# A change to a kernel

A Trainium2 kernel in Tile. Each change is traced through the code before it is run; then its result is given, and at the end why.

## The inputs

The reference program's inputs, by name, type and shape:

~~~text
x: float32 [8, 100, 512]
ctx_1024: float32 [8, 722, 512]
mask_BxS2_bk0: bool [8, 722]
g_xattn: float32 [2]
g_ffn: float32 [2]
L0_xattn_ln_x_g: float32 [512]
L0_xattn_ln_x_b: float32 [512]
L0_xattn_ln_l_g: float32 [512]
L0_xattn_ln_l_b: float32 [512]
L0_xattn_Wq: float32 [512, 1024]
L0_xattn_Wkv: float32 [512, 2048]
L0_xattn_Wout: float32 [1024, 512]
L0_xattn_ln_o_g: float32 [512]
L0_xattn_ln_o_b: float32 [512]
L0_ffn_router_w: float32 [512, 4]
L0_ffn_router_b: float32 [4]
L0_ffn_w1: float32 [4, 512, 2048]
L0_ffn_w3: float32 [4, 512, 2048]
L0_ffn_w2: float32 [4, 2048, 512]
L1_xattn_Wq: float32 [512, 512]
L1_xattn_bq: float32 [512]
L1_xattn_Wk: float32 [512, 512]
L1_xattn_bk: float32 [512]
L1_xattn_Wv: float32 [512, 512]
L1_xattn_bv: float32 [512]
L1_xattn_Wo: float32 [512, 512]
L1_xattn_bo: float32 [512]
L1_ffn_Wg: float32 [8, 512]
L1_ffn_W1: float32 [8, 1024, 512]
L1_ffn_W2: float32 [8, 1024, 512]
L1_ffn_W3: float32 [8, 512, 1024]
~~~

## The kernel

This version passes the check below. Parts that the changes do not touch are left out, as marked.

~~~python
from contextlib import ExitStack
import concourse.bass as bass
import concourse.tile as tile
from concourse import mybir
from concourse._compat import with_exitstack
from concourse.masks import make_identity
FP = mybir.dt.float32
U8 = mybir.dt.uint8
I32 = mybir.dt.int32
AF = mybir.ActivationFunctionType
ALU = mybir.AluOpType
AX = mybir.AxisListType
PSUM = bass.MemoryType.PSUM
P = 128
B = 8
S = 100
D = 512
KC = D // P
NT = B * S
HALF = NT // 2
CTX = 722
KEYS = CTX + S
# ... lines 23 to 25 left out
H1, D1 = 16, 32
STRIDE = 16
M1 = CTX // STRIDE
# ... lines 29 to 33 left out
FEW = P
FK = S + FEW
PAIRS = B // 2
WHOLE = 2 * P
EARLY0, EARLY1 = 6, 5
SLOTS0 = (2, 0, 4, (2 * NT - WHOLE + E0 * (WHOLE - 1)) // WHOLE)
SLOTS1 = (2, 4, 3, (2 * NT - 2 * EARLY1 * S // E1 + E1 * (WHOLE - 1)) // WHOLE)
LEAD = 2 * P
FMAX = 3.4028234663852886e38
CT = [(t * P, min(P, CTX - t * P)) for t in range((CTX + P - 1) // P)]
KT_ = [(t * P, min(P, KEYS - t * P)) for t in range((KEYS + P - 1) // P)]
NKT = len(KT_)
V_XG, V_XB, V_LG, V_LB, V_BQ, V_BK, V_BV = range(7)
R_OG, R_OB, R_BO = range(3)
@with_exitstack
def flamingo_gated(
# ... lines 50 to 53 left out
    ctx_heads: bass.AP,
# ... lines 55 to 75 left out
):
    nc = tc.nc
    const = ctx.enter_context(tc.tile_pool(name="const", bufs=1))
    state = ctx.enter_context(tc.tile_pool(name="state", bufs=1))
    small = ctx.enter_context(tc.tile_pool(name="small", bufs=4))
    dram = ctx.enter_context(tc.tile_pool(name="dram", bufs=1, space=bass.MemoryType.DRAM))
    ident = const.tile([P, P], FP, name="ident")
    make_identity(nc, ident)
    neg_half = const.tile([P, 8], FP, name="neg_half")
    nc.gpsimd.memset(neg_half, -0.5)
    keep = ctx.enter_context(tc.tile_pool(name="keep", bufs=1))
    k1T = keep.tile([P, H1 // 4, B * M1], FP, name="k1T")
    v1T = keep.tile([P, H1 // 4, B * M1], FP, name="v1T")
    lg0 = state.tile([S, B, E0], FP, name="lg0")
    outp = tc.alloc_tile_pool(name="a_out", bufs=1, side="right")
    wpool = tc.alloc_tile_pool(name="a_w", bufs=1)
    prep = tc.alloc_tile_pool(name="p_w", bufs=1, side="right")
    m8 = prep.tile([PAIRS, 2 * CTX], U8, name="m8")
    nc.sync.dma_start(m8, mask.rearrange("(i j) t -> i (j t)", j=2))
    xs = [state.tile([S, D], FP, tag=f"x{b}", name=f"x{b}") for b in range(B)]
    def load_x(*bs):
        for b in bs:
            nc.sync.dma_start(xs[b], x[b])
    load_x(0, 1)
    vp = const.tile([P, 7, KC], FP, name="vp")
    nc.sync.dma_start(vp, vecs_p)
# ... lines 102 to 106 left out
    wq = wpool.tile([P, KC, IN0], FP, name="wq")
    wo = outp.tile([P, IN0 // P, D], FP, name="wo")
    oT0 = outp.tile([P, IN0 // P, 2 * S], FP, name="oT0")
    wq_r = wq0.rearrange("(kc p) n -> p kc n", p=P)
    for i in range(4):
        cut = bass.ts(i, IN0 // 4)
        nc.sync.dma_start(wq[:, :, cut], wq_r[:, :, cut])
    def row(i, name, pool=const):
        t = pool.tile([S, D], FP, name=name)
# ... lines 116 to 118 left out
    bo, load_bo = row(R_BO, "bo")
# ... lines 120 to 122 left out
    def load_kv0(pool, bufs):
        wkv_r = wkv0.rearrange("(kc p) n -> p kc n", p=P)
        tiles = []
        for i in range(4):
            t = pool.tile([P, KC, 512], FP, tag=("wk", "wv")[i // 2], name="wkv", bufs=bufs)
# ... lines 128 to 142 left out
    def fold_gates():
        for v in (og, ob):
            nc.gpsimd.tensor_scalar(v, v, t_attn[0][:S], None, ALU.mult)
        nc.gpsimd.tensor_scalar(bo, bo, t_attn[1][:S], None, ALU.mult)
# ... lines 147 to 149 left out
    nc.gpsimd.affine_select(
        below, ones, pattern=[[1, P]], compare_op=ALU.is_gt, fill=0.0, base=0,
# ... lines 152 to 170 left out
    xnd = dram.tile([LEAD + NT, D], FP, name="xnd")
    xr = dram.tile([LEAD + NT, D], FP, name="xr")
    blank = const.tile([P, P], FP, name="blank")
    nc.vector.memset(blank, 0.0)
    def load_blank():
        for t in (xnd, xr, out):
            nc.sync.dma_start(
                t[:LEAD].rearrange("(p a) (k n) -> p (a k) n", p=P, n=P),
                blank.unsqueeze(1).to_broadcast([P, LEAD // P * KC, P]),
# ... lines 180 to 189 left out
    nc.gpsimd.memset(again, 1.0)
    nc.gpsimd.memset(again[:, :, 0:1], 0.0)
    def stats(src, n, mv, i):
        st = small.tile([P, 6], FP, tag="st", name="st", bufs=8)
        nc.vector.bn_stats(st[:n], src)
        nc.vector.bn_aggr(mv[:n, i, :], st[:n])
# ... lines 196 to 202 stand in the diff
        )
    lane = wpool.tile([P, 1], FP, name="lane")
    nc.gpsimd.iota(
        lane, pattern=[[0, 1]], base=0, channel_multiplier=1,
        allow_small_or_imprecise_dtypes=True,
    )
    cum = wpool.tile([PAIRS, 2 * CTX], FP, name="cum")
    most = wpool.tile([1, 1], I32, name="most")
# ... lines 211 to 219 stand in the diff
        )
        top = prep.tile([1, 1], FP, name="top")
        nc.vector.tensor_reduce(top, pm[:, :PAIRS], AX.X, ALU.max)
        nc.vector.tensor_copy(most, top)
    prep.release()
    few = nc.values_load(most, min_val=0, max_val=2 * CTX)
    def project_out(b, ps, tag, work, y_tag="y", y_bufs=1):
        oT = oT0[:, :, bass.ts(b % 2, S)]
        py = ps.tile([P, 512], FP, tag=tag, name="py")
# ... lines 229 to 236 left out
        mv = small.tile([P, 1, 2], FP, tag="mv", name="mv", bufs=6)
        stats(py[:S], S, mv, 0)
        rstd(mv, S, 0)
        y = work.tile([S, D], FP, tag=y_tag, name=f"y{b}", bufs=y_bufs)
# ... lines 241 to 243 left out
        nc.gpsimd.tensor_tensor(xs[b], xs[b], ob, ALU.add)
        nc.vector.scalar_tensor_tensor(
            xs[b], y, mv[:S, 0, 1:2], xs[b], ALU.mult, ALU.add
        )
    def route(b, ps, tag, work, w, lg, acc, copy, queue):
        mv = small.tile([P, 1, 2], FP, tag="mv", name="mv", bufs=6)
        stats(xs[b], S, mv, 0)
        rstd(mv, S, 0)
        xn = work.tile([S, D], FP, tag="xn", name=f"xn{b}", bufs=1)
        normalize(xn, xs[b], mv, S, 0)
        queue.dma_start(xnd[token_rows(b), :], xn)
        queue.dma_start(acc[token_rows(b), :], xs[b])
        pt = ps.tile([P, 512], FP, tag=tag, name="pt_r")
        for kc in range(KC):
            nc.tensor.transpose(
                pt[:, bass.ts(kc, S)], xn[:, bass.ts(kc, P)], ident[:S, :S]
            )
        xT = work.tile([P, KC * S], FP, tag="xTb", name=f"xTb{b}", bufs=1)
        copy(xT, pt[:, : KC * S])
        e = lg.shape[2]
        def logits():
            pl = pt[:S, KC * S : KC * S + e]
# ... lines 266 to 271 left out
    def over(t, e):
        return t.unsqueeze(2).to_broadcast([*t.shape, e])
# ... lines 274 to 290 left out
    def gates_0(new, lg):
        b = lg.shape[1]
        p = new("gp", [S, b, E0])
        nc.vector.tensor_tensor(p, lg, rb.unsqueeze(1).to_broadcast([S, b, E0]), ALU.add)
# ... lines 295 to 315 left out
    def pieces_of(flat):
        at = 0
        def new(name, shape):
# ... lines 319 to 326 left out
            elif len(shape) == 4:
# ... lines 328 to 330 left out
    class First:
# ... lines 332 to 337 left out
        def find(self, space, ps, tag):
            new = pieces_of(space)
# ... lines 340 to 343 left out
            yield
# ... lines 345 to 356 left out
            yield
# ... lines 358 to 366 left out
            yield
            mine = new("mine", [S, 4, E, b])
            v.tensor_tensor(
                mine, q[:S],
                one[:S, 0].unsqueeze(1).unsqueeze(3).to_broadcast([S, 4, E, b]), ALU.mult,
# ... lines 372 to 380 left out
            what = new("what", [S, b, 2])
            v.tensor_copy(what[:, :, 0], tokens[:S, :b])
            v.tensor_scalar_mul(what[:, :, 1], p4[:, 3], self.t_gate[:S])
            yield
            place = new("place", [S, b, WHOLE])
            v.tensor_tensor(
# ... lines 387 to 392 stand in the diff
                    nc.tensor.matmul(
                        pe[:, bass.ts(t, 2)], place[:, k, bass.ts(t, P)], what[:, k],
                        start=(k == 0), stop=(k == b - 1),
                    )
            yield
            both = new("both", [P, 2, 2])
# ... lines 399 to 406 left out
    first0 = First(E0, EARLY0, lg0, gates_0, t_ffn[0])
    first1 = First(E1, EARLY1, lg1, gates_1, t_ffn[1])
    def keys_values_1(weights, load, ps, tag):
        state_ = {}
        def step(c, kc):
            if (c, kc) == (0, 0):
                state_["w"] = weights()
            if kc == 0:
                state_["p"] = [ps.tile([P, 512], FP, tag=tag, name="pkv1") for _ in range(2)]
            ch = load(c, kc)
            for w, p in zip(state_["w"], state_["p"]):
                for r in range(4):
# ... lines 419 to 425 stand in the diff
                    )
            if kc == KC - 1:
                for t, p, v in zip((k1T, v1T), state_["p"], (V_BK, V_BV)):
                    nc.scalar.activation(
                        t[:, c, :], p[:, : B * M1], AF.Identity, bias=vp[:, v, c : c + 1]
                    )
# ... lines 432 to 443 stand in the diff
    def attend_to_all():
        ph = ExitStack()
        ld = ph.enter_context(tc.tile_pool(name="a_ld", bufs=3))
        kvp = ph.enter_context(tc.tile_pool(name="a_kv", bufs=1))
        work = ph.enter_context(tc.tile_pool(name="a_work", bufs=2))
        ps_mm = ph.enter_context(tc.tile_pool(name="a_mm", bufs=3, space=PSUM))
        ps_s = ph.enter_context(tc.tile_pool(name="a_s", bufs=1, space=PSUM))
        ps_t = ph.enter_context(tc.tile_pool(name="a_t", bufs=2, space=PSUM))
        ps_o = ph.enter_context(tc.tile_pool(name="a_o", bufs=1, space=PSUM))
        def prepare(b):
            kvT = kvp.tile([P, KC, KEYS], FP, tag="kvT", name=f"kvT{b}")
            m8 = ld.tile([S, CTX], U8, tag="m8", name=f"m8_{b}", bufs=2)
            nc.sync.dma_start(m8, mask[b].partition_broadcast(S))
            bias = work.tile([S, KEYS], FP, tag="bias", name=f"bias{b}")
            nc.gpsimd.tensor_scalar(bias[:, :CTX], m8, BIG, -BIG, ALU.mult, ALU.add)
            nc.gpsimd.memset(bias[:, CTX:], 0.0)
            for g0 in (0, 4):
                group = CT[g0 : g0 + 4]
                base = group[0][0]
                width = sum(n for _, n in group)
                xns = []
                for i, (t0, n) in enumerate(group):
                    ct = ld.tile([P, D], FP, tag="ct", name=f"ct{b}_{g0 + i}", bufs=4)
                    nc.sync.dma_start(ct[:n], ctx_in[b, t0 : t0 + n, :])
                    mv = small.tile([P, 1, 2], FP, tag="mv", name="mv", bufs=6)
                    stats(ct[:n], n, mv, 0)
                    rstd(mv, n, 0)
                    normalize(ct[:n], ct[:n], mv, n, 0)
                    xns.append(ct)
                for kc in range(KC):
                    pt = ps_mm.tile([P, 512], FP, tag="mm", name="pt_c")
                    for ct, (t0, n) in zip(xns, group):
                        nc.tensor.transpose(
                            pt[:, t0 - base : t0 - base + n],
                            ct[:n, bass.ts(kc, P)],
                            ident[:n, :n],
                        )
                    nc.scalar.activation(
                        kvT[:, kc, base : base + width],
                        pt[:, :width],
                        AF.Identity,
                        bias=vp[:, V_XB, kc : kc + 1],
                        scale=vp[:, V_XG, kc : kc + 1],
                    )
            la = ld.tile([S, D], FP, tag="la", name=f"la{b}", bufs=1)
            mv = small.tile([P, 1, 2], FP, tag="mv", name="mv", bufs=6)
            stats(xs[b], S, mv, 0)
            rstd(mv, S, 0)
            normalize(la, xs[b], mv, S, 0)
            mv = small.tile([P, 1, 2], FP, tag="mv", name="mv", bufs=6)
            stats(la, S, mv, 0)
            rstd(mv, S, 0)
            normalize(la, la, mv, S, 0)
            pt = ps_mm.tile([P, 512], FP, tag="mm", name="pt_l")
            for kc in range(KC):
                nc.tensor.transpose(
                    pt[:, bass.ts(kc, S)], la[:, bass.ts(kc, P)], ident[:S, :S]
                )
            for kc in range(KC):
                nc.vector.tensor_scalar(
                    kvT[:, kc, CTX:],
                    pt[:, bass.ts(kc, S)],
                    vp[:, V_LG, kc : kc + 1],
                    vp[:, V_LB, kc : kc + 1],
# ... lines 508 to 511 left out
            for g in range(2):
                pq = ps_mm.tile([P, 512], FP, tag="mm", name="pq")
                for j in range(4):
                    c = 4 * g + j
                    for kc in range(KC):
                        nc.tensor.matmul(
                            pq[:, bass.ts(j, S)],
                            wq[:, kc, bass.ts(c, P)],
                            kvT[:, kc, CTX:],
# ... lines 521 to 528 left out
            return kvT, bias, qT
        def project_k(b, kvT, c):
            kT = work.tile([P, KEYS], FP, tag="kT", name=f"kT{b}_{c}", bufs=2)
            for hf in range(2):
                pk = ps_mm.tile([P, 512], FP, tag="mm", name="pk")
                for kc in range(KC):
                    nc.tensor.matmul(
                        pk[:, :KH],
                        wk[c // 4][:, kc, bass.ts(c % 4, P)],
                        kvT[:, kc, bass.ts(hf, KH)],
# ... lines 539 to 543 left out
        def project_v(b, kvT, hf):
            v = kvp.tile([P, NKT, 512], FP, tag="v", name=f"v{b}_{hf}", bufs=2)
            for t, (k0, n) in enumerate(KT_):
                pv = ps_mm.tile([P, 512], FP, tag="mm", name="pv")
                for kc in range(KC):
                    nc.tensor.matmul(
                        pv[:n],
                        kvT[:, kc, k0 : k0 + n],
                        wv[hf][:, kc, :],
# ... lines 553 to 560 left out
        def softmax(h, qT, kT, bias, sums):
# ... lines 562 to 573 left out
            nc.vector.tensor_tensor_reduce(
                out=pr.rearrange("p (f k) -> p f k", f=2),
                in0=ps[:S, :, :KH],
                in1=bias.rearrange("p (f k) -> p f k", f=2),
                scale=-1.0,
# ... lines 579 to 583 left out
            nc.scalar.activation(
                pr, pr, AF.Exp, bias=nmax, scale=-1.0, accum_out=sums[:, h : h + 1]
            )
            return pr
        def weigh(h, pr, v, po):
            prT = work.tile([P, NKT, S], FP, tag="prT", name="prT")
            for t0, t1 in ((0, 4), (4, NKT)):
                pt = ps_t.tile([P, 512], FP, tag="t", name="ps_t")
                for t in range(t0, t1):
                    k0, n = KT_[t]
                    nc.tensor.transpose(
                        pt[:n, bass.ts(t - t0, S)], pr[:, k0 : k0 + n], ident[:S, :S]
                    )
                full = sum(KT_[t][1] == P for t in range(t0, t1))
                nc.vector.tensor_copy(
                    prT[:, t0 : t0 + full, :].rearrange("p t s -> p (t s)"),
                    pt[:, : full * S],
                )
                if t0 + full < t1:
                    n = KT_[t0 + full][1]
                    nc.scalar.copy(
                        prT[:n, t0 + full, :], pt[:n, bass.ts(full, S)]
                    )
            for t, (_, n) in enumerate(KT_):
# ... lines 608 to 614 left out
        def finish_half(b, hf, po, sums, oT):
            rs = small.tile([S, 8], FP, tag="rs", name="rs")
            nc.vector.reciprocal(rs, sums[:, bass.ts(hf, 8)])
            o = work.tile([S, 512], FP, tag="o", name=f"o{b}_{hf}")
            nc.vector.tensor_tensor(
                o.rearrange("p (h d) -> p h d", d=D0),
                po[:S].rearrange("p (h d) -> p h d", d=D0),
                rs.unsqueeze(2).to_broadcast([S, 8, D0]),
                ALU.mult,
            )
            pt = ps_t.tile([P, 512], FP, tag="t", name="ps_ot")
            for j in range(4):
                nc.tensor.transpose(
                    pt[:, bass.ts(j, S)], o[:, bass.ts(j, P)], ident[:S, :S]
                )
            nc.scalar.copy(
                oT[:, 4 * hf : 4 * hf + 4, :],
                pt[:, : 4 * S].rearrange("p (c s) -> p c s", s=S),
            )
        wk, wv = load_kv0(kvp, 2)
# ... lines 635 to 637 left out
        for b in range(B):
            kvT, bias, qT = ready
            sums = work.tile([S, H0], FP, tag="sums", name=f"sums{b}")
            oT = oT0[:, :, bass.ts(b % 2, S)]
            kT = project_k(b, kvT, 0)
            v = project_v(b, kvT, 0)
            for hf in range(2):
                po = ps_o.tile([P, 512], FP, tag="o", name=f"po{b}_{hf}")
                last = None
                for h in range(8 * hf, 8 * hf + 8):
                    pr = softmax(h, qT, kT, bias, sums)
                    if h % 2 and h + 1 < H0:
                        kT = project_k(b, kvT, h // 2 + 1)
                    if last is not None:
                        weigh(*last, v, po)
                    last = (h, pr)
                if hf == 0:
                    v_next = project_v(b, kvT, 1)
                elif b + 1 < B:
# ... lines 657 to 661 left out
            if b < EARLY0:
                project_out(b, ps_mm, "mm", work, "o", 2)
                route(b, ps_mm, "mm", work, rw, lg0, xr, nc.vector.tensor_copy, nc.gpsimd)()
        space = kvp.tile([P, NKT, 512], FP, tag="v", name="space", bufs=2)
        for _ in first0.find(space.rearrange("p t n -> p (t n)"), ps_mm, "mm"):
            pass
        for _, step in keys_values_1(
            lambda: [
# ... lines 670 to 678 stand in the diff
        ph.close()
    def attend_to_few():
        ph = ExitStack()
        ld = ph.enter_context(tc.tile_pool(name="f_ld", bufs=2))
        kvp = ph.enter_context(tc.tile_pool(name="f_kv", bufs=2))
        work = ph.enter_context(tc.tile_pool(name="f_work", bufs=2))
        ps_s = ph.enter_context(tc.tile_pool(name="f_s", bufs=1, space=PSUM))
        index = kvp.tile([P, PAIRS], I32, name="index", bufs=1)
        counts = kvp.tile([P, PAIRS, 2], FP, name="counts", bufs=1)
        idx = kvp.tile([P, PAIRS, 4], FP, name="idx", bufs=1)
        quarter = CTX // 2
        def find(i):
            for k in range(4):
                pc = ps_mm.tile([P, 512], FP, tag="mm", name="pc")
                nc.tensor.matmul(
                    pc[:, :quarter],
                    ident[:PAIRS, i : i + 1].to_broadcast([PAIRS, P]),
                    cum[:, bass.ts(k, quarter)],
                    start=True,
                    stop=True,
                )
                le = work.tile([P, quarter], FP, tag="cT", name="le")
                nc.vector.tensor_scalar(
                    le, pc[:, :quarter], lane, None, ALU.is_le, ALU.add,
                    accum_out=idx[:, i, k : k + 1],
                )
                if k % 2:
                    nc.scalar.copy(
                        counts[:, i, k // 2 : k // 2 + 1], pc[:, quarter - 1 : quarter]
                    )
            at = small.tile([P, 1], FP, tag="at", name="at")
            nc.vector.tensor_reduce(at, idx[:, i], AX.X, ALU.add)
            nc.vector.tensor_scalar(
                index[:, i : i + 1], at, float(2 * CTX - 1), float(i * 2 * CTX),
                ALU.min, ALU.add,
            )
        class Pair:
            def __init__(self, i):
                self.i = i
                self.bs = (2 * i, 2 * i + 1)
                n = S + FK
                flat = kvp.tile([P, KC * n + FEW], FP, tag="kvT", name=f"kvT{i}", bufs=1)
                self.kvT = flat[:, : KC * n].rearrange("p (k n) -> p k n", n=n)
                self.lats = [
                    flat[:, k * n : k * n + 2 * FK].rearrange("p (j k) -> p j k", j=2)[:, :, :S]
                    for k in range(KC)
                ]
# ... lines 726 to 731 stand in the diff
                    out_offset=None,
                    in_=ctx_in.rearrange("b t d -> (b t) d"),
# ... lines 734 to 749 stand in the diff
                    stats(xs[b], S, mv, j)
                rstd(mv, S, 0, 2)
                for j, b in enumerate(self.bs):
                    la = ld.tile([S, D], FP, tag=f"la{j}", name=f"la{b}", bufs=1)
                    normalize(la, xs[b], mv, S, j)
                    self.las.append(la)
                mv = small.tile([P, 2, 2], FP, tag="mv2", name="mv2", bufs=4)
                for j, la in enumerate(self.las):
                    stats(la, S, mv, j)
# ... lines 759 to 764 stand in the diff
                normalize(self.ct, self.ct, mv, P, 0)
                self.bias = []
                for j in range(2):
                    bias = work.tile([S, FK], FP, tag=f"bias{j}", name=f"bias{i}_{j}")
                    lat = bias[:, :S] if j == 0 else bias[:, FEW:]
                    own = bias[:, S:] if j == 0 else bias[:, :FEW]
                    nc.gpsimd.memset(lat, 0.0)
                    nc.gpsimd.tensor_scalar(
                        own, lanes[:S, :FEW], counts[:S, i, j : j + 1], -BIG,
                        ALU.is_ge, ALU.mult,
                    )
                    self.bias.append(bias)
                other = work.tile([S, FEW], FP, tag="cT", name=f"other{i}")
                nc.gpsimd.tensor_scalar(
                    other, lanes[:S, :FEW], counts[:S, i, 0:1], -BIG, ALU.is_lt, ALU.mult,
                )
# ... lines 781 to 805 stand in the diff
                    for kc in range(KC):
                        nc.tensor.matmul(
                            pq[:, bass.ts(i, 2 * S)].rearrange("p (j s) -> p j s", j=2),
                            wq[:, kc, bass.ts(c0 + i, P)],
                            self.lats[kc],
                            start=(kc == 0),
# ... lines 812 to 818 left out
            def keys(self, c):
                pk = ps_mm.tile([P, 512], FP, tag="mm", name="pk_f")
                for kc in range(KC):
                    nc.tensor.matmul(
                        pk[:, : S + FK],
                        wk[c // 4][:, kc, bass.ts(c % 4, P)],
                        self.kvT[:, kc],
# ... lines 826 to 828 left out
                nc.scalar.copy(self.kT[:, c], pk[:, : S + FK])
            def values(self, t, hf):
                k0, n = ((0, S), (S, FEW), (FK, S))[t]
                pv = ps_mm.tile([P, 512], FP, tag="mm", name="pv_f")
                for kc in range(KC):
                    nc.tensor.matmul(
                        pv[:n],
                        self.kvT[:, kc, k0 : k0 + n],
                        wv[hf][:, kc, :],
# ... lines 838 to 841 left out
        def softmax(p, c):
            ps = ps_s.tile([P, 2, 512], FP, tag="s", name="ps_sf")
            for j in range(2):
                for r in range(2):
                    rows = bass.ts(r, D0)
                    nc.tensor.matmul(
                        ps[:S, r, bass.ts(j, FK)],
                        p.qT[rows, c, j, :],
                        p.kT[rows, c, bass.ds(j * S, FK)],
# ... lines 851 to 853 left out
            pr = work.tile([S, 2, 2, FK], FP, tag="pr", name="pr_f")
            sm = small.tile([S, 2, 2], FP, tag="smf", name="sm_f")
            for j in range(2):
                for r in range(2):
                    nmax = small.tile([S, 1], FP, tag="nmaxf", name="nmax", bufs=8)
                    nc.vector.tensor_tensor_reduce(
                        out=pr[:, r, j],
                        in0=ps[:S, r, bass.ts(j, FK)],
                        in1=p.bias[j],
                        scale=-1.0,
# ... lines 864 to 868 left out
                    nc.scalar.activation(
                        pr[:, r, j], pr[:, r, j], AF.Exp, bias=nmax, scale=-1.0,
# ... lines 871 to 873 left out
            nc.vector.tensor_tensor(
                pr, pr, sm.unsqueeze(3).to_broadcast([S, 2, 2, FK]), ALU.mult
            )
            return c, pr
        def weigh(p, c, pr, po):
            pl = ps_t.tile([P, 512], FP, tag="tl", name="ps_tl")
            pc = ps_t.tile([P, 512], FP, tag="tc", name="ps_tc")
            for r in range(2):
                for j in range(2):
                    lat = pr[:, r, j, :S] if j == 0 else pr[:, r, j, FEW:]
                    nc.tensor.transpose(
                        pl[:S, bass.ts(2 * r + j, S)], lat, ident[:S, :S]
                    )
            for r in range(2):
                for j in range(2):
                    own = pr[:, r, j, S:] if j == 0 else pr[:, r, j, :FEW]
                    nc.tensor.transpose(
                        pc[:, bass.ts(2 * r + j, S)], own, ident[:S, :S]
# ... lines 892 to 912 left out
                        start=False,
                        stop=True,
                        skip_group_check=True,
                    )
        ps_mm = ph.enter_context(tc.tile_pool(name="f_mm", bufs=3, space=PSUM))
        ps_t = ph.enter_context(tc.tile_pool(name="f_t", bufs=1, space=PSUM))
# ... lines 919 to 927 stand in the diff
                find(1)
        fold_gates()
        kv1 = keys_values_1(
            lambda: [
# ... lines 932 to 938 stand in the diff
        for i in range(PAIRS):
            fill = before
            following = None
            if i + 1 < PAIRS:
# ... lines 943 to 958 stand in the diff
            done = cost = 0
            last = po = None
            n = IN0 // P
            def finish(c, pr):
                nonlocal po
                if c % 2 == 0:
                    po = ps_o.tile([P, 512], FP, tag="o", name="po_f")
                weigh(pair, c, pr, po)
# ... lines 967 to 970 left out
            for c in range(n):
                now = softmax(pair, c)
                while done < len(fill) and cost < whole * (c + 1) / n:
                    cost += fill[done][0]
                    fill[done][1]()
                    done += 1
                if last is not None:
# ... lines 978 to 980 left out
            before = [
                (6.9, lambda b=b: project_out(b, ps_mm, "mm", work)) for b in pair.bs
            ]
            routes = [
                (1.6, lambda b=b: route(b, ps_mm, "mm", work, rw, lg0, xr, nc.vector.tensor_copy, nc.gpsimd)()) for b in pair.bs
            ]
            pair = following
# ... lines 988 to 996 left out
    def weight(tag, src, bufs=2):
        t = wts.tile([P, 4, 512], FP, tag=tag, name=tag, bufs=bufs)
        if len(src.shape) == 3:
            nc.sync.dma_start(t, src.rearrange("o (c p) n -> p (o c) n", p=P))
        else:
            nc.sync.dma_start(t, src.rearrange("(c p) n -> p c n", p=P))
        return t
    def dispatch(E, slots, first, wk_, ps_pool):
        n192, n128, _, n256 = slots
# ... lines 1006 to 1011 left out
        yield
# ... lines 1013 to 1032 left out
        yield
        def vec(name, k=1):
            return wk_.tile([P, k, E], FP, tag=name, name=name)
        def halved(dst, src, bits, name):
            i = wk_.tile(list(src.shape), I32, tag=name, name=name)
            v.tensor_copy(i, src)
            v.tensor_scalar(i, i, bits, None, ALU.logical_shift_right)
            v.tensor_copy(dst, i)
# ... lines 1041 to 1055 left out
        def running(k, src):
            v.tensor_tensor_scan(ends[:, k], src, zeros[:, :E], 0.0, ALU.add, ALU.add)
# ... lines 1058 to 1064 left out
        yield
# ... lines 1066 to 1085 left out
        yield
# ... lines 1087 to 1089 left out
        v.tensor_tensor(
            row, upto[:S].rearrange("p e b -> p b e"),
            first.taken[:S].unsqueeze(1).to_broadcast([S, B, E]), ALU.subtract,
# ... lines 1093 to 1101 left out
        yield
        hl = wk_.tile([S, 2, 2, B], FP, tag="hl", name="hl")
        for k in range(2):
            t = wk_.tile([S, 2, B, E], FP, tag="pick", name="pick")
            v.tensor_tensor(
                t, s12, at2[:, k].unsqueeze(1).to_broadcast([S, 2, B, E]), ALU.mult
# ... lines 1108 to 1112 left out
        yield
        def wide(t, n):
            return t.rearrange("p c b -> p (c b)").unsqueeze(2).to_broadcast([S, 2 * B, n])
        of = wk_.tile([S, 2 * B, 2, n], FP, tag="of", name="of")
        v.tensor_tensor(
            of[:, :, 0], wide(hl[:, 0], n),
            lanes[:S, :n].unsqueeze(1).to_broadcast([S, 2 * B, n]), ALU.is_equal,
        )
        v.tensor_tensor(of[:, :, 1], of[:, :, 0], wide(g, n), ALU.mult)
        v.tensor_tensor(
            of[:, :, 0], of[:, :, 0],
            tokens[:S].unsqueeze(2).to_broadcast([S, 2 * B, n]), ALU.mult,
# ... lines 1125 to 1127 left out
        group = D // P
        for h in range(2 * B // group):
            place = wk_.tile([S, group, P], FP, tag="xn", name="place")
            v.tensor_tensor(
                place, at3[:, bass.ts(h, group)],
                lanes[:S, :P].unsqueeze(1).to_broadcast([S, group, P]), ALU.is_equal,
# ... lines 1134 to 1142 left out
            if h % 2:
                yield
        m = n192 + n128 + n256
        plan = wk_.tile([1, m + 1], FP, tag="plan", name="plan")
        k0 = 0
# ... lines 1148 to 1171 left out
    class Mixture:
# ... lines 1173 to 1185 left out
        def fetch(self, rows, k0, T, upto=B):
            xts = []
            for k in range(k0, k0 + (T + P - 1) // P):
                xt = ein.tile([P, D], FP, tag="xt", name="xt", bufs=4)
                nc.gpsimd.indirect_dma_start(
                    out=xt,
                    out_offset=None,
                    in_=xnd[: LEAD + upto * S],
                    in_offset=bass.IndirectOffsetOnAxis(ap=rows[:, k : k + 1], axis=0),
                )
                xts.append(xt)
            return xts
        def begin_rows(self):
            self.xts = self.fetch(self.first.rows, 0, WHOLE, self.first.early)
# ... lines 1200 to 1202 left out
        def run(self, before, late, ahead, pace):
# ... lines 1204 to 1208 left out
            ps = ph.enter_context(tc.tile_pool(name="e_ps", bufs=2, space=PSUM))
# ... lines 1210 to 1212 left out
            def transposed(xts):
                xT = ein.tile([P, KC, WHOLE], FP, tag="xTs", name="xTs", bufs=2)
                for t, xt in enumerate(xts):
                    pt = ps.tile([P, 512], FP, tag="m", name="pt_s")
                    for kc in range(KC):
                        nc.tensor.transpose(
                            pt[:, bass.ts(kc, P)], xt[:, bass.ts(kc, P)], ident
                        )
                    nc.vector.tensor_copy(
                        xT[:, :, bass.ts(t, P)], pt.rearrange("p (k s) -> p k s", s=P)
                    )
                return xT
            def slot(e, w0, T, xT, rows, gate, k0, step, before_last):
                cuts = [(t, min(P, T - t)) for t in range(0, T, P)]
                pys = [ps.tile([P, 512], FP, tag="y", name="py_e") for _ in cuts]
# ... lines 1228 to 1238 left out
                for fg in range(F // FG):
                    w1, w3, w2 = w0 if fg == 0 and w0 else self.weights(e, fg)
                    hT = hid.tile([P, FG // P, WHOLE], FP, tag="hT", name="hT")
                    for i in range(FG // P):
# ... lines 1243 to 1259 left out
                        step()
                    if last is not None:
                        down(*last)
                    last = (fg, hT, w2)
                following = before_last()
                down(*last)
                earlier = None
                for i, ((c, n), py) in enumerate(zip(cuts, pys)):
                    k = k0 + i
                    y = wk_.tile([P, D], FP, tag="ye", name="ye")
# ... lines 1270 to 1279 left out
                    if earlier is not None:
                        tc.declare_no_dep(
                            add.ins, earlier.ins, reason="rows of one slot are different"
                        )
                    earlier = add
                return following
            rest = {}
            def steps():
                yield from before(ps, dw)
                logits = []
                for b in late:
# ... lines 1291 to 1295 left out
                    yield
                for step in logits:
                    step()
                    yield
                rest["plan"] = yield from dispatch(E, self.slots, first, dw, ps)
                rest["xts"] = self.fetch(rest["plan"][0], 0, sizes[0])
            todo = steps()
            for _ in range(ahead):
                next(todo)
            def ready():
                while "xts" not in rest:
                    next(todo)
                return transposed(rest["xts"])
            xT = slot(
                self.e, self.w0, WHOLE, transposed(self.xts), first.rows, first.gate, 0,
                lambda: [next(todo, None) for _ in range(pace)], ready,
# ... lines 1312 to 1317 left out
            def one(j, xT, before_last):
                return slot(
                    self.expert(plan[0:1, j : j + 1]), None, sizes[j], xT, rows, gate,
                    firsts[j], lambda: next(todo, None), before_last,
                )
            for j in range(whole + always):
                xts = None
                if j + 1 < whole + always:
                    xts = self.fetch(rows, firsts[j + 1], sizes[j + 1])
                xT = one(j, xT, lambda: transposed(xts) if xts else None)
            for _ in todo:
                pass
            def further(j):
                if j < n256:
                    with tc.If(n > j):
                        k = whole + j
                        one(k, transposed(self.fetch(rows, firsts[k], sizes[k])), lambda: None)
# ... lines 1335 to 1337 left out
    wq_1 = kv1.tile([P, KC, D], FP, name="wq_1")
    wo_1 = kv1.tile([P, KC, D], FP, name="wo_1")
    apart = [
        [kv1.tile([P, H1 // 4, 4, M1], FP, name=f"apart{k}{i}") for i in range(2)]
        for k in "kv"
    ]
    mix = Mixture(F0, SLOTS0, first0, rw, xr, f0_w1, f0_w3, f0_w2)
    mix.begin_rows()
    mix.begin_weights()
    for t in apart[0] + apart[1]:
        nc.gpsimd.memset(t, 0.0)
    load_square(wq_1, wq1)
    load_square(wo_1, wo1)
    def last_outputs(ps, work):
# ... lines 1352 to 1358 stand in the diff
    with ExitStack() as ph:
        att = ph.enter_context(tc.tile_pool(name="c_att", bufs=1))
        wk_ = ph.enter_context(tc.tile_pool(name="c_wk", bufs=2))
        ps_s = ph.enter_context(tc.tile_pool(name="c_s", bufs=2, space=PSUM))
        ps_t = ph.enter_context(tc.tile_pool(name="c_t", bufs=2, space=PSUM))
        ps_o = ph.enter_context(tc.tile_pool(name="c_o", bufs=1, space=PSUM))
        mix = Mixture(F1, SLOTS1, first1, wg, out, f1_w1, f1_w2, f1_w3)
        xT = att.tile([P, KC, NT], FP, name="xT1")
        qT = att.tile([P, KC, NT], FP, name="q1T")
        heads = (S, 2, 8, M1)
# ... lines 1369 to 1375 stand in the diff
            for kc in range(KC):
                nc.tensor.transpose(
                    pt[:, 0, bass.ts(kc, S)], xn[:, bass.ts(kc, P)], ident[:S, :S]
                )
            nc.scalar.copy(
# ... lines 1381 to 1386 stand in the diff
                nc.tensor.matmul(
                    pq[:, :HALF],
                    wq_1[:, kc, bass.ts(c, P)],
                    xT[:, kc, bass.ts(hf, HALF)],
                    start=(kc == 0),
                    stop=(kc == KC - 1),
                )
            nc.scalar.activation(
                qT[:, c, bass.ts(hf, HALF)], pq[:, :HALF], AF.Identity,
                bias=vp[:, V_BQ, c : c + 1],
            )
        def set_apart(b):
            keys, tmp = apart[0][b % 2], apart[1][b % 2]
            for t, src, copy in (
                (keys, k1T, nc.gpsimd.tensor_copy), (tmp, v1T, nc.scalar.copy)
            ):
                for r in range(4):
                    rows = bass.ts(r, D1)
                    copy(t[rows, :, r, :], src[rows, :, bass.ts(b, M1)])
            vals = wk_.tile([2 * M1, H1 // 4, 2, 2 * D1], FP, tag="vals", name="vals")
            for h in range(2):
                pt = ps_t.tile([P, 512], FP, tag="t", name="pt_v")
                for c in range(H1 // 4):
                    nc.tensor.transpose(
                        pt[: 2 * M1, bass.ts(c, P)],
                        tmp[:, c, 2 * h : 2 * h + 2, :].rearrange("p r k -> p (r k)"),
                        ident,
                    )
                nc.scalar.copy(
                    vals[:, :, h, :],
                    pt[: 2 * M1].rearrange("p (c n) -> p c n", c=4)[:, :, bass.ts(h, 2 * D1)],
                )
            return keys, vals
        def scores_1(b, keys):
            ps = ps_s.tile([P, 2, 512], FP, tag="s", name="ps_s1")
            for c in range(H1 // 4):
                nc.tensor.matmul(
                    ps[:S, c // 2, bass.ts(c % 2, 4 * M1)],
# ... lines 1425 to 1429 left out
            sv = ps[:S, :, : 8 * M1].rearrange("p a (h k) -> p a h k", h=8)
# ... lines 1431 to 1433 left out
            nc.vector.tensor_tensor(
                pr, sv, mx.unsqueeze(3).to_broadcast(list(heads)), ALU.subtract
            )
            nc.scalar.activation(pr, pr, AF.Exp, scale=D1 ** -0.5)
            return pr
        def divide_1(pr):
# ... lines 1440 to 1442 left out
            nc.vector.tensor_tensor(
                pr, pr, sm.unsqueeze(3).to_broadcast(list(heads)), ALU.mult
            )
        def transposed_1(pr):
            flat = pr.rearrange("p a h k -> p (a h k)")
            prT = wk_.tile([2 * M1, H1 // 2, S], FP, tag="prT1", name="prT1")
            for g in range(2):
                pt = ps_t.tile([P, 512], FP, tag="t", name="ps_t1")
                for i in range(4):
                    nc.tensor.transpose(
                        pt[: 2 * M1, bass.ts(i, S)],
                        flat[:, bass.ts(4 * g + i, 2 * M1)],
                        ident[:S, :S],
                    )
                nc.scalar.copy(
                    prT[:, bass.ts(g, 4), :].rearrange("p c s -> p (c s)"),
                    pt[: 2 * M1, : 4 * S],
                )
            return prT
        def weigh_1(vals, prT):
            po = ps_o.tile([P, 512], FP, tag="o", name="po1")
            for c in range(H1 // 4):
# ... lines 1465 to 1476 left out
        def project_1(b, oT):
# ... lines 1478 to 1486 left out
            nc.vector.scalar_tensor_tensor(
                xs[b], py[:S], t_attn[1][:S], xs[b], ALU.mult, ALU.add
            )
        half = B // 2
        keys, vals = set_apart(0)
        for b in range(half):
# ... lines 1493 to 1514 stand in the diff
                    b - 1, ps_t, "t", wk_, wg, lg1, out, nc.scalar.copy, nc.sync
                )
            oT = weigh_1(vals, prT)
# ... lines 1518 to 1524 stand in the diff
            if logits is not None:
# ... lines 1526 to 1537 stand in the diff
    import numpy as np
    import concourse.bacc as bacc
    from concourse.bass_utils import run_bass_kernel_spmd
    a = {k: np.asarray(v) for k, v in inputs.items()}
    def columns(*names):
        return np.stack([a[n].reshape(KC, P).T for n in names], axis=1)
    ctx_heads = (
# ... lines 1545 to 1551 stand in the diff
        "ctx": a["ctx_1024"],
        "ctx_heads": ctx_heads,
        "mask": a["mask_BxS2_bk0"],
        "gates": np.concatenate([a["g_xattn"], a["g_ffn"]]),
        "vecs_p": columns(
            "L0_xattn_ln_x_g", "L0_xattn_ln_x_b", "L0_xattn_ln_l_g",
# ... lines 1558 to 1589 left out
    args.append(nc.dram_tensor("out_dram", (LEAD + NT, D), FP, kind="ExternalOutput").ap())
# ... lines 1591 to 1593 left out
    return r.results[0]["out_dram"][LEAD:].reshape(B, S, D)
~~~

## The check

Each version is built for the chip and then run in the instruction-level simulator with its race detector on. The run must end, and the outputs must be finite and agree with the reference within bounds. A version can fail by a data race, a semaphore race, a deadlock, NaN or inf, wrong values, a read of memory that it has not written, or a refusal by the build. The simulator fills memory that was never written with NaN and refuses most reads of bytes that still belong to an earlier tile. Tile gives a tile its slot at its first write; tiles of one tag take their slots in the order in which the code first writes them, while other ready work may be reordered; a deadlock over slots is found when the kernel is built.

## Change 1, to the kernel above

~~~diff
--- before.py
+++ after.py
@@ -196,7 +196,7 @@
     def rstd(mv, n, i, k=1):
         v = mv[:n, i : i + k, 1:2]
         nc.gpsimd.tensor_scalar(v, v, EPS, None, ALU.add)
-        nc.gpsimd.tensor_tensor(v, v, neg_half[:n, :k].unsqueeze(2), ALU.pow)
+        return nc.gpsimd.tensor_tensor(v, v, neg_half[:n, :k].unsqueeze(2), ALU.pow)
     def normalize(dst, src, mv, n, i):
         nc.vector.tensor_scalar(
             dst, src, mv[:n, i, 0:1], mv[:n, i, 1:2], ALU.subtract, ALU.mult
@@ -211,9 +211,7 @@
     with ExitStack() as ph:
         ps_c = ph.enter_context(tc.tile_pool(name="p_ps", bufs=1, space=PSUM))
         nc.vector.tensor_copy(cum, m8)
-        zero = prep.tile([PAIRS, 2 * CTX], FP, name="zero")
-        nc.gpsimd.memset(zero, 0.0)
-        nc.vector.tensor_tensor_scan(cum, cum, zero, 0.0, ALU.add, ALU.add)
+        nc.vector.tensor_tensor_scan(cum, cum, cum, 0.0, ALU.add, ALU.max)
         pm = ps_c.tile([1, 512], FP, name="pm")
         nc.tensor.transpose(
             pm[:, :PAIRS], cum[:, 2 * CTX - 1 : 2 * CTX], ident[:PAIRS, :PAIRS]
@@ -387,6 +385,7 @@
                 place, over(rank, WHOLE),
                 lanes[:S].unsqueeze(1).to_broadcast([S, b, WHOLE]), ALU.is_equal,
             )
+            yield
             pe = ps.tile([P, 512], FP, tag=tag, name="pe_f")
             for t in range(2):
                 for k in range(b):
@@ -419,7 +418,7 @@
                     nc.tensor.matmul(
                         p[bass.ts(r, D1), : B * M1],
                         w[:, kc, bass.ts(4 * c + r, D1)],
-                        ch[:, r, : B * M1],
+                        ch[:, r],
                         start=(kc == 0),
                         stop=(kc == KC - 1),
                         skip_group_check=True,
@@ -432,12 +431,18 @@
         for c in range(H1 // 4):
             for kc in range(KC):
                 yield 1.3, lambda c=c, kc=kc: step(c, kc)
-    def load_heads(t, c, kc):
-        nc.sync.dma_start(
-            t[:, :, : B * M1],
-            ctx_heads[bass.ts(c, 4), bass.ts(kc, P), :].rearrange("h p n -> p h n"),
-        )
-        return t
+    def load_heads(pool):
+        spare_ = wq.rearrange("p k n -> p (k n)").rearrange("p (i n) -> p i n", i=2)
+        def load(c, kc):
+            if kc < 2:
+                t = pool.tile([P, KC, 512], FP, tag="wv", name="ch", bufs=2)
+                t = t.rearrange("p k n -> p (k n)")
+            else:
+                t = spare_[:, kc - 2]
+            t = t[:, : 4 * B * M1].rearrange("p (r n) -> p r n", r=4)
+            nc.sync.dma_start(t, ctx_heads[c, kc])
+            return t
+        return load
     def load_square(t, src):
         nc.sync.dma_start(t, src.rearrange("(c p) n -> p c n", p=P))
         return t
@@ -670,9 +675,7 @@
                 load_square(kvp.tile([P, KC, 512], FP, tag="wk", name="wkv1", bufs=2), w)
                 for w in (wk1, wv1)
             ],
-            lambda c, kc: load_heads(
-                kvp.tile([P, KC, 512], FP, tag="wv", name="ch", bufs=2), c, kc
-            ),
+            load_heads(kvp),
             ps_mm, "mm",
         ):
             step()
@@ -726,6 +729,8 @@
                 self.qT = kvp.tile([P, IN0 // P, 2, S], FP, tag="qT", name=f"qT{i}")
                 self.kT = kvp.tile([P, IN0 // P, S + FK], FP, tag="kT", name=f"kT{i}")
                 self.v = kvp.tile([P, 3, IN0], FP, tag="v", name=f"v{i}")
+            def fetch(self):
+                i = self.i
                 self.ct = ld.tile([P, D], FP, tag="ct", name=f"ct{i}", bufs=1)
                 nc.gpsimd.indirect_dma_start(
                     out=self.ct,
@@ -734,16 +739,16 @@
                     in_offset=bass.IndirectOffsetOnAxis(ap=index[:, i : i + 1], axis=0),
                 )
             def steps(self):
-                yield 1.4, self.inputs
+                yield 0.9, self.latents
                 for c in range(0, IN0 // P, 2):
                     yield 2.7, lambda c=c: self.queries(c)
+                yield 0.5, self.context
                 for c in range(IN0 // P):
                     yield 2.2, lambda c=c: self.keys(c)
                 for t in range(3):
                     for hf in range(2):
                         yield 3.5, lambda t=t, hf=hf: self.values(t, hf)
-            def norms(self):
-                i = self.i
+            def norm_latents(self):
                 self.las = []
                 mv = small.tile([P, 2, 2], FP, tag="mv2", name="mv2", bufs=4)
                 for j, b in enumerate(self.bs):
@@ -759,6 +764,8 @@
                 rstd(mv, S, 0, 2)
                 for j, la in enumerate(self.las):
                     normalize(la, la, mv, S, j)
+            def norm_context(self):
+                i = self.i
                 mv = small.tile([P, 1, 2], FP, tag="mv", name="mv", bufs=6)
                 stats(self.ct, P, mv, 0)
                 rstd(mv, P, 0)
@@ -781,25 +788,26 @@
                 nc.gpsimd.tensor_tensor(
                     self.bias[1][:, :FEW], self.bias[1][:, :FEW], other, ALU.add
                 )
-            def inputs(self):
-                for src, n, k0, g, o in (
-                    (self.las[0], S, 0, V_LG, V_LB),
-                    (self.las[1], S, FK, V_LG, V_LB),
-                    (self.ct, P, S, V_XG, V_XB),
-                ):
-                    pt = ps_mm.tile([P, 512], FP, tag="mm", name="pt_f")
-                    for kc in range(KC):
-                        nc.tensor.transpose(
-                            pt[:, bass.ts(kc, n)], src[:, bass.ts(kc, P)], ident[:n, :n]
-                        )
-                    for kc in range(KC):
-                        nc.scalar.activation(
-                            self.kvT[:, kc, k0 : k0 + n],
-                            pt[:, bass.ts(kc, n)],
-                            AF.Identity,
-                            bias=vp[:, o, kc : kc + 1],
-                            scale=vp[:, g, kc : kc + 1],
-                        )
+            def features(self, src, n, k0, g, o, eng):
+                pt = ps_mm.tile([P, 512], FP, tag="mm", name="pt_f")
+                for kc in range(KC):
+                    nc.tensor.transpose(
+                        pt[:, bass.ts(kc, n)], src[:, bass.ts(kc, P)], ident[:n, :n]
+                    )
+                for kc in range(KC):
+                    dst = self.kvT[:, kc, k0 : k0 + n]
+                    part = pt[:, bass.ts(kc, n)]
+                    scale, bias = (vp[:, v, kc : kc + 1] for v in (g, o))
+                    if eng is nc.scalar:
+                        nc.scalar.activation(dst, part, AF.Identity, bias=bias, scale=scale)
+                    else:
+                        nc.vector.tensor_scalar(dst, part, scale, bias, ALU.mult, ALU.add)
+            def latents(self):
+                for j in range(2):
+                    eng = nc.vector if self.i == 0 and j == 1 else nc.scalar
+                    self.features(self.las[j], S, j * FK, V_LG, V_LB, eng)
+            def context(self):
+                self.features(self.ct, P, S, V_XG, V_XB, nc.scalar)
             def queries(self, c0):
                 pq = ps_mm.tile([P, 512], FP, tag="mm", name="pq_f")
                 for i in range(2):
@@ -919,9 +927,11 @@
         ps_o = ph.enter_context(tc.tile_pool(name="f_o", bufs=1, space=PSUM))
         wk, wv = load_kv0(kvp, 2)
         load_rest()
+        pair = Pair(0)
+        pair.norm_latents()
         find(0)
-        pair = Pair(0)
-        pair.norms()
+        pair.fetch()
+        pair.norm_context()
         for k, (_, step) in enumerate(pair.steps()):
             step()
             if k == IN0 // P // 2:
@@ -932,7 +942,7 @@
                 load_square(kvp.tile([P, KC, 512], FP, tag="wk", name="wkv1"), w)
                 for w in (wk1, wv1)
             ],
-            lambda c, kc: load_heads(kvp.tile([P, KC, 512], FP, tag="wv", name="ch"), c, kc),
+            load_heads(kvp),
             ps_mm, "mm",
         )
         before, routes = [], []
@@ -943,16 +953,18 @@
                 if i:
                     find(i + 1)
                 following = Pair(i + 1)
-                following.norms()
+                following.fetch()
+                following.norm_latents()
+                following.norm_context()
                 fill = fill + list(following.steps())
             else:
                 space = kvp.tile([P, IN0 // P, S + FK], FP, tag="kT", name="space")
-                find = first0.find(space.rearrange("p c n -> p (c n)"), ps_mm, "mm")
+                choice = first0.find(space.rearrange("p c n -> p (c n)"), ps_mm, "mm")
                 kv = list(kv1)
                 fill = fill + kv[:4] + routes + kv[4:6]
-                for step in kv[6:12]:
-                    fill += [(0.5, lambda: next(find, None)), step]
-                fill += kv[12:]
+                for step in kv[6:13]:
+                    fill += [(0.5, lambda: next(choice, None)), step]
+                fill += kv[13:]
                 routes = []
             fill = fill + routes
             whole = sum(cost for cost, _ in fill)
@@ -1352,7 +1364,7 @@
         for b in range(EARLY0, B):
             project_out(b, ps, "m", work)
             yield
-    mix.run(last_outputs, range(EARLY0, B), 3, 1)
+    mix.run(last_outputs, range(EARLY0, B), 2, 1)
     outp.release()
     for b in range(B):
         nc.sync.dma_start(xs[b], xr[token_rows(b), :])
@@ -1369,7 +1381,7 @@
         def normed(b):
             mv = small.tile([P, 1, 2], FP, tag="mv", name="mv", bufs=6)
             stats(xs[b], S, mv, 0)
-            rstd(mv, S, 0)
+            root = rstd(mv, S, 0)
             xn = ein.tile([P, D], FP, tag="xt", name=f"xn1_{b}", bufs=4)[:S]
             normalize(xn, xs[b], mv, S, 0)
             pt = ps_s.tile([P, 2, 512], FP, tag="s", name="pt_x")
@@ -1381,6 +1393,7 @@
                 xT[:, :, bass.ts(b, S)],
                 pt[:, 0, : KC * S].rearrange("p (k s) -> p k s", s=S),
             )
+            return root
         def queries_1(hf, c):
             pq = ps_t.tile([P, 512], FP, tag="t", name="pq1")
             for kc in range(KC):
@@ -1493,22 +1506,18 @@
             normed(b)
         for c in range(KC):
             queries_1(0, c)
-            normed(half + c)
+            root = normed(half + c)
         pr = scores_1(0, keys)
         for c in range(KC):
             queries_1(1, c)
         divide_1(pr)
         find = first1.find(xT.rearrange("p k n -> p (k n)"), ps_t, "t")
-        def look(b, n):
-            if b > EARLY1:
-                for _ in range(n):
-                    next(find, None)
         following = set_apart(1)
         for b in range(B):
-            nc.gpsimd.tensor_tensor(xs[b], xs[b], bo, ALU.add)
+            with tc.issue_after(root.ins):
+                nc.gpsimd.tensor_tensor(xs[b], xs[b], bo, ALU.add)
             after = scores_1(b + 1, following[0]) if b + 1 < B else None
             prT = transposed_1(pr)
-            look(b, 1)
             logits = None
             if b:
                 logits = route(
@@ -1518,7 +1527,11 @@
             if after is not None:
                 divide_1(after)
                 vals = following[1]
-            look(b, 1)
+            if b == EARLY1 + 1:
+                next(find)
+            elif b > EARLY1 + 1:
+                next(find)
+                next(find)
             project_1(b, oT)
             if b + 2 < B:
                 following = set_apart(b + 2)
@@ -1526,12 +1539,13 @@
                 logits()
             if b == EARLY1:
                 next(find)
+            elif b == EARLY1 + 1:
                 next(find)
-            if b == EARLY1 + 1:
-                look(b, 1)
                 mix.begin_weights()
+            elif b > EARLY1 + 1:
+                next(find)
             pr = after
-        look(B, 6)
+        next(find, None)
         mix.begin_rows()
     mix.run(lambda ps, work: iter(()), range(B - 1, B), 0, 2)
 def kernel(**inputs):
@@ -1545,7 +1559,8 @@
         a["ctx_1024"][:, : M1 * STRIDE]
         .reshape(B, M1, STRIDE, D)
         .transpose(2, 3, 0, 1)
-        .reshape(STRIDE, D, B * M1)
+        .reshape(H1 // 4, 4, KC, P, B * M1)
+        .transpose(0, 2, 3, 1, 4)
     )
     arrays = {
         "x": a["x"],
~~~

### Trace

1. Hunks in order.
- `rstd` returns its last Pool instruction.
- `zero` goes; the scan reads `cum` twice with `ALU.max`.
- `First.find` gains a `yield` before `pe`.
- The kv1 moving operand becomes `ch[:, r]`; `load_heads(pool)` alternates tag `wv` tiles with two halves of `wq`; both call sites follow.
- `Pair.__init__` loses the gather to `fetch`; `norms` splits in two; `inputs` becomes `features`, `latents`, `context`; `steps` is reordered.
- `attend_to_few` reorders the set-up of pair 0, and `choice` runs in seven slots.
- `mix.run` gets `ahead` 2 instead of 3.
- `normed` returns `root`; the `bo` adds sit under `tc.issue_after(root.ins)`.
- The `next(find)` calls move.
- The host lays `ctx_heads` out in five dimensions.

2. The scan: does `(cum + state) max cum` still count? The mask holds 0 or 1, so the state starts at 0.0 and never falls. For 1,0,1: max(1,1)=1, max(1,0)=1, max(2,1)=2. The second operand never wins over the sum. Both inputs are the same four partitions, so they start in one quadrant, and each output element lands where its own input was already consumed. The `tensor_copy(cum, m8)` writes all 2*722 columns first. It holds; the removed memset had no other printed reader.

3. `load_heads` shapes. `IN0` is 1024: `wk[c // 4]` with 512 columns each serves c = 0..7. The flat `wq` is 4*1024 = 4096 elements, so `i=2` gives halves of 2048. One chunk needs 4*8*45 = 1440 elements, and a `[P, 4, 512]` tile holds 2048. Both branches cut to 1440 and split as r=4, n=360. For kc = 0, 1 a `wv` tile is used; for kc = 2, 3, `spare_[:, 0]` and `spare_[:, 1]`. The matmul then takes `ch[:, r]`, 360 wide, against output `p[..., :360]`. All 360 are written by the DMA.

4. Host order: old source was head 4c+r, row kc*128+p. The reshape `(4, 4, KC, P, 360)` indexes [c][r][kc][p][n]; `transpose(0, 2, 3, 1, 4)` makes [c][kc][p][r][n]. `ctx_heads[c, kc]` is therefore [P, 4, 360], the same values as before. The innermost axis stays contiguous in the transposed view. The declaration of the DRAM tensor is left out; no printed device line indexes the old form any more.

5. Does a DMA into `wq` hit weights still needed? `wq` is read by `queries` and by `prepare`. In the few path, the steps of pair 3 join the fill at i=2. The while loop at c = 7 runs until `cost` reaches `whole`, and kv1 steps start at i=3, so all query matmuls precede the first spare write in program order. Tile adds the write-after-read wait, because the views are of one tracked tile. In the all path `keys_values_1` follows the whole b loop. Between c=0 and c=1 the same half is rewritten after four reading matmuls, again tracked. The `wv` tag now sees eight chunk tiles instead of sixteen over two slots, and `values` of pair 3 has been issued before them.

6. The extra yield changes a count. Printed yields in `First.find` were five and are now six, so completion takes seven `next` calls; the omitted lines could hide one, but the old loop made six calls (`kv[6:12]`), matching five. New few path: `kv[6:13]` gives seven. PSUM tag `mm` has three slots: `pe` is written in call 6, before kv[11] (c=2, kc=3), while two `pkv1` tiles are open; that is three. Call 7 reads `pe` before kv[12] opens two new ones. Nothing there waits on a later tile.

7. Layer 1 calls, by hand, where a bare `next(find)` would raise on exhaustion. b=5: one at the end (1). b=6: one before `project_1` (2), one at the end (3). b=7: two (4, 5), one at the end (6). After the loop: `next(find, None)` (7), with a default. So no StopIteration escapes, and `first1.rows` exist before `mix.begin_rows()`. Call 1 comes after `logits()` of batch 4, the last of `EARLY1` = 5 batches. `pe` is written in call 6 and read in call 7 with no other `ps_t` allocation between. In call 2 a tile of tag `t` could be open beside the `pt` of `route`; that `pt`'s release needs only the route's own transposes, copies and logits matmul, which depend on no later `t` tile, so no cycle forms from printed lines. `xT` as scratch: the last `queries_1` is traced before b=0.

8. The pair. Are `lats` written before `queries`? `latents` writes columns `j * FK`, that is 0..99 and 228..327. `lats` reads offsets 0..99 and 228..327 of each kc block of 328; the last view ends at 3*328+456 = 1440, the width of `flat`. The gathered context goes to 100..227 in `context`, placed after four `queries` and before `keys`, which reads all 328. No read meets an unwritten column.

9. Names and order in the set-up: `Pair(0)`, `norm_latents` (reads `xs[0]`, `xs[1]`, loaded by `load_x(0, 1)`), then `find(0)` writing `index[:, 0:1]` and `counts`, then `fetch` and `norm_context`. `fetch` and `norm_context` set `i = self.i`; `norm_latents` prints no use of `i`. `find(1)` runs after k=4, the last queries step, and before `following.fetch()` at i=0. Tags `ct` and `la0`/`la1` have one slot; the old pair's readers `latents` and `context` ran in the set-up loop (pair 0) or in an earlier fill, so the new first writes wait on something already issued.

10. `features` on Vector: `tensor_scalar(dst, part, scale, bias, mult, add)` reads one PSUM tensor, and its two [P, 1] scalars are both fp32 from `vp`, which the Trainium skill's Vector page requires to share a dtype. Output is SBUF. The value x*scale+bias equals the activation's up to rounding. Where `eng is nc.scalar` is false, the other branch still computes the same numbers up to rounding.

11. `issue_after`: `root` is the Pool `pow` of `normed(7)`, the last loop trip c=3. The `bo` adds are Pool too and get an order edge to it. `root` depends on `stats(xs[7])`, which reads the value loaded from `xr`, not any `bo` add, so the edge cannot close a cycle. `.ins` is the attribute used in `add.ins`.

12. `ahead` 2: the two `last_outputs` yields are consumed up front, and routing of batch 6 becomes the first paced step. `ready` still drains `todo` until `"xts"` exists, and `route(7)` waiting for `xTb` of batch 6 depends only on its logits matmul, which needs nothing later. The route call lines are left out; dependencies still cover `xnd` and `xr`.

13. Weighing: no fault followed from the printed lines. The riskiest new access is the DMA into `wq` through `spare_`; it is closed by `yield 2.7, lambda c=c: self.queries(c)` lying in an earlier fill plus Tile's tracking. Remaining doubt is a slot cycle in the omitted parts of `find`. The forecast is a pass.

Verdict before the run: it passes the check (chance of passing: 83 in 100).

### Result

The version passed the check. It also gave the right result on a Trainium2 chip.

## Why change 1 passed

A near version read memory that it had not written, or went out of bounds:

~~~text
RuntimeError: Attempt to read data for sbuf tensor f_rows4_182 (id: 46) accessed memory that's uninitialized
~~~

From that version to this one:

~~~diff
--- before.py
+++ after.py
@@ -963,7 +963,7 @@
                 kv = list(kv1)
                 fill = fill + kv[:4] + routes + kv[4:6]
-                for step in kv[6:12]:
+                for step in kv[6:13]:
                     fill += [(0.5, lambda: next(choice, None)), step]
-                fill += kv[12:]
+                fill += kv[13:]
                 routes = []
             fill = fill + routes
~~~

The easiest place to break was the number of resumptions of `First.find`. Its printed yields were five, and the added `yield` after the `place` comparison makes six. A generator with six yields needs seven `next` calls to run the code behind its last one. `for step in kv[6:13]` supplies seven `next(choice, None)` calls; `fill += kv[13:]` keeps every key/value step in place.

Call 6 runs the `pe` matmuls and stops at the sixth yield. Call 7 runs the tail that begins with `both = new("both", [P, 2, 2])`. The near version had `kv[6:12]`, six calls, so in `attend_to_few` the tail was never traced. `mix.begin_rows()` then hands `self.first.rows` to the indirect gather. The message reports an uninitialized read of `f_rows4_182`; that this is `first0.rows`, written in the tail, is likely, since the lines that write it are left out. The default in `next(choice, None)` does nothing to detect a missing call.

The rule, that the generator must be driven to its end before its result is read, comes from the code; the message shows the consequence.

The trace in hindsight. Step 6 decided it: six yields, seven calls, `kv[6:13]` gives seven, with call 6 before kv[11] and call 7 before kv[12]. The near run confirms that count; step 13 instead ranked the `spare_` DMA riskiest. Step 5 is false where it says "after four reading matmuls": each chunk is read under two weights times four values of r, so eight; the ordering conclusion stands. Step 6 allowed that omitted lines "could hide one"; the run settles that seven calls suffice. Steps 7, 12 and 13 left slot cycles partly to unseen lines; the pass shows that the build found none.

To carry over. When a yield is added to a generator that is driven by a fixed number of `next` calls, recount the calls at each driver: n yields need n + 1 calls before anything written after the last yield may be read.
